# A change to a kernel

A Trainium2 kernel in raw Bass. Each change is traced through the code before it is run; then its result is given, and at the end why.

## The inputs

From the reference program:

~~~python
kernel_name = 'mk_recurrent_d1_jaxref_r8_2ecb94'
~~~

The reference program's inputs, by name, type and shape:

~~~text
L0_attn_hidden_states: float32 [8, 512, 256]
L0_attn_q_a_w: float32 [192, 256]
L0_attn_q_a_ln_w: float32 [192]
L0_attn_q_b_w: float32 [3072, 192]
L0_attn_kv_a_w: float32 [128, 256]
L0_attn_kv_a_ln_w: float32 [64]
L0_attn_kv_b_w: float32 [4096, 64]
L0_attn_o_w: float32 [256, 2048]
L0_ffn_w1: float32 [8, 256, 1024]
L0_ffn_b1: float32 [8, 1024]
L0_ffn_w2: float32 [8, 1024, 256]
L0_ffn_b2: float32 [8, 256]
~~~

## The kernel

This version passes the check below. Parts that the changes do not touch are left out, as marked.

~~~python
from contextlib import ExitStack
import numpy as np
import concourse.bass as bass
from concourse import mybir
FP32 = mybir.dt.float32
FP32R = mybir.dt.float32r
FP16 = mybir.dt.float16
ALU = mybir.AluOpType
ACT = mybir.ActivationFunctionType
P = 128
BATCH, SEQ, DIM = 8, 512, 256
TOKENS = BATCH * SEQ
HEADS, NOPE, ROPE, VDIM = 16, 128, 64, 128
QK = NOPE + ROPE
Q_LORA, KV_LORA = 192, 64
EXPERTS, FF = 8, 1024
CAP = SEQ // EXPERTS
# ... lines 18 to 20 left out
TILES = SEQ // P
KD = DIM // P
GROUPS = 4
GH = HEADS // GROUPS
HW = KV_LORA + ROPE
GW = GH * HW
LATENT = Q_LORA + KV_LORA + ROPE
# ... lines 28 to 40 stand in the diff
NEG = -3.0e38
def fp(ap):
    return ap.bitcast(FP32)
def build(nc, x, q_a_w, q_a_ln, q_b_w, kv_a_w, kv_a_ln, kv_b_w, o_w, w1, b1, w2, b2, cos_t, sin_t, out):
    z_dram = nc.dram_tensor("z_scratch", [TOKENS, DIM], FP32, kind="Internal").ap()
    xt_dram = nc.dram_tensor("xt_scratch", [P, 2, KD, TOKENS], FP32, kind="Internal").ap()
    ctx = ExitStack()
    with ctx:
        def sb(name, shape, dt=FP32, where=ctx):
            return where.enter_context(nc.sbuf_tensor(name, shape, dt))
# ... lines 51 to 57 stand in the diff
            wq_h=sb("wq_h", [P, 2, HEADS * HW], FP32R),
            wq_l=sb("wq_l", [P, 2, HEADS * HW], FP32R),
            wo_h=sb("wo_h", [P, HEADS // 2, DIM], FP32R),
            wo_l=sb("wo_l", [P, HEADS // 2, DIM], FP32R),
            b1t=sb("b1t", [P, EXPERTS * FT]),
        )
        with ExitStack() as two:
            xt_h = two.enter_context(nc.sbuf_tensor("xt_h", [P, KD, TOKENS], FP32R))
            xt_l = two.enter_context(nc.sbuf_tensor("xt_l", [P, KD, TOKENS], FP32R))
# ... lines 67 to 73 stand in the diff
            )
            with ExitStack() as own:
# ... lines 76 to 82 stand in the diff
            w2, b2):
    assert BATCH == PAIRS
    def sb(name, shape, dt=FP32):
# ... lines 86 to 92 stand in the diff
    mean_var = sb("mean_var", [P, TILES, 2])
    rstd = sb("rstd", [P, TILES])
    wa_in = sb("wa_in", [P, 3, DIM])
    b1_in = sb("b1_in", [EXPERTS * FT, P])
# ... lines 97 to 110 left out
    s_const = sem("constants_made")
# ... lines 112 to 135 left out
    def steps(engine, step, between=None):
# ... lines 137 to 145 left out
    with nc.Block() as block:
        @block.sync
        def _(sp):
            def step(b, odd, last):
# ... lines 150 to 157 left out
                sp.dma_start(wo_in[:, odd], o_rows[:, :, bass.ds(b * 2 * VDIM, 2 * VDIM)]).then_inc(s_w[odd], 16)
            steps(sp, step)
# ... lines 160 to 177 stand in the diff
                pool.tensor_scalar(rstd[:], mean_var[:, :, 1], LN_EPS, None, ALU.add).then_inc(s_eps, 1)
                pool.wait_ge(s_eps, b + 1)
                pool.tensor_tensor(rstd[:], rstd[:], minus_half[:, 0:TILES], ALU.pow).then_inc(s_rstd, 1)
# ... lines 181 to 183 left out
                pool.tensor_tensor(w, w, kv_ln[:, :].unsqueeze(1).to_broadcast([P, 4, KV_LORA]),
                                   ALU.mult).then_inc(s_gain, 1)
            steps(pool, step)
        @block.scalar
        def _(act):
# ... lines 189 to 200 left out
            for dst, src in small:
                act.dma_start(dst, src).then_inc(s_small, 16)
            act.wait_ge(s_small, 16 * SMALL)
            def step(b, odd, last):
# ... lines 205 to 209 left out
                for k in range(KD):
                    act.wait_ge(s_tr, KD * b + k + 1)
                    act.copy(xt_h[:, k, bass.ds(b * SEQ, SEQ)], norm_bank[odd][k][:, :]).then_inc(s_hi, 1)
# ... lines 213 to 215 left out
            def down():
                for k in range(KD):
                    act.wait_ge(s_job, k + 1)
                    act.copy(keep["wa_h"][:, k, :], down_bank(k)[:, 0:LATENT]).then_inc(s_job_hi, 1)
            steps(act, step, down)
        @block.vector
        def _(dve):
# ... lines 223 to 235 left out
            def step(b, odd, last):
# ... lines 237 to 254 left out
                for k in range(KD):
                    dve.wait_ge(s_hi, KD * b + k + 1)
                    dve.tensor_tensor(xt_l[:, k, bass.ds(b * SEQ, SEQ)], norm_bank[odd][k][:, :],
                                      fp(xt_h[:, k, bass.ds(b * SEQ, SEQ)]), ALU.subtract).then_inc(s_lo, 1)
# ... lines 259 to 262 left out
            def down():
# ... lines 264 to 267 left out
                dve.wait_ge(s_job, KD + 1)
                dve.tensor_copy(keep["b1t"][:, :], down_bank(KD)[:, 0:EXPERTS * FT]).then_inc(s_job_free, 1)
# ... lines 270 to 273 left out
        def _(pe):
            def step(b, odd, last):
# ... lines 276 to 278 left out
                if last:
                    pe.wait_ge(s_job_free, KD + 1)
# ... lines 281 to 296 left out
                for k in range(KD):
                    pe.wait_ge(s_lo, KD * b + k + 1)
# ... lines 299 to 308 left out
            def down():
                pe.wait_ge(s_small, 16 * SMALL)
                pe.wait_ge(s_query_free, 2 + BATCH - 2)
                for k in range(KD):
                    if k == 1:
                        pe.wait_ge(s_wot, 1 + BATCH - 1)
                    for i, rows in enumerate((P, P, ROPE)):
                        ins = pe.transpose(down_bank(k)[:, i * P:i * P + rows], wa_in[0:rows, i, k * P:(k + 1) * P],
                                           ident[0:rows, 0:rows])
                    ins.then_inc(s_job, 1)
# ... lines 319 to 332 stand in the diff
    act_h = sb("act_h", [P, 4, CAP * BATCH], FP32R)
    act_l = sb("act_l", [P, 4, CAP * BATCH], FP32R)
    z = sb("z", [P, TILES, DIM])
    up = bank[0:4]
# ... lines 337 to 342 stand in the diff
    s_w1s = sem("w1_split")
    s_w2s = sem("w2_split")
# ... lines 345 to 349 left out
    s_z = sem("z_ready")
# ... lines 351 to 354 left out
    with nc.Block() as block:
        @block.sync
        def _(sp):
            sp.wait_ge(s_w1, 16)
            sp.dma_start(w1_in[:, 1], w1_rows[:, 1]).then_inc(s_w1, 16)
            sp.wait_ge(s_w2s, FT)
            sp.dma_start(w2_in[:, :, :], w2_rows[:, 1]).then_inc(s_w2, 16)
            sp.sem_inc(s_zst, 32)
            def load(e):
                sp.wait_ge(s_w1, 16 * (e + 2))
                sp.wait_ge(s_w1s, FT * (e + 1))
                sp.dma_start(w1_in[:, bass.ds(e % 2, 1)].rearrange("p o k f -> p (o k) f"),
                             w1_rows[:, bass.ds((e + 2) % EXPERTS, 1)].rearrange("p e k f -> p (e k) f")) \
                    .then_inc(s_w1, 16)
# ... lines 369 to 390 stand in the diff
            return w1_in[:, bass.ds(e % 2, 1), :, k * P:(k + 1) * P]
        @block.scalar
        def _(act):
            def split_w1(e, k):
                act.wait_ge(s_w1, 16 * (e + 1))
                act.copy(w1_tile(w1_h, k).unsqueeze(1), w1_loaded(e, k)).then_inc(s_w1h, 1)
            def split_w2(loads, k):
                act.wait_ge(s_w2, 16 * loads)
                act.copy(w2_h[:, k, :], w2_in[:, k, :]).then_inc(s_w2h, 1)
# ... lines 400 to 404 left out
            with act.Fori(0, EXPERTS) as e:
                for k in range(FT + LAG + 1):
                    if k < FT:
                        act.wait_ge(s_up, FT * e + k + 1)
                        act.wait_ge(s_act, FT * e + k + 1)
                        act.activation(gelu[:, k % 2, :], up[k % 4][:, :], ACT.Gelu,
                                       bias=keep["b1t"][:, bass.ds(e * FT + k, 1)]).then_inc(s_gelu, 1)
# ... lines 412 to 416 left out
        def _(dve):
# ... lines 418 to 421 left out
            def split_w2(done, k):
                dve.wait_ge(s_w2h, done + k + 1)
# ... lines 424 to 426 left out
            dve.sem_inc(s_z, TILES)
            for k in range(FT):
# ... lines 429 to 435 stand in the diff
                        dve.wait_ge(s_gelu, 4 + FT * e + k + 1)
                        dve.wait_ge(s_down, FT * e + k + 1)
                        dve.tensor_copy(act_h[:, k % 4, :], gelu[:, k % 2, :]).then_inc(s_act_h, 1)
                        dve.wait_ge(s_act_h, FT * e + k + 1)
                        dve.tensor_tensor(act_l[:, k % 4, :], gelu[:, k % 2, :], fp(act_h[:, k % 4, :]),
                                          ALU.subtract).then_inc(s_act, 1)
                        split_w1(e + 1, k)
                    if k > LAG:
# ... lines 444 to 452 stand in the diff
            x_h = xt_h[:, :, :].rearrange("p k (b s) -> p k b s", s=SEQ)
            x_l = xt_l[:, :, :].rearrange("p k (b s) -> p k b s", s=SEQ)
            with pe.Fori(0, EXPERTS) as e:
                for k in range(FT + LAG):
                    if k < FT:
                        pe.wait_ge(s_w1s, FT * e + k + 1)
                        pe.wait_ge(s_gelu, FT * e + k + 1)
                        ps = up[k % 4][:, :].rearrange("p (b c) -> p b c", c=CAP)
# ... lines 461 to 467 left out
                    if k >= LAG:
# ... lines 469 to 471 left out
                        if j == 0:
                            pe.wait_ge(s_z, TILES * (e + 1))
# ... lines 474 to 481 left out
def attend(nc, own, bank, keep, xt_dram, z_dram, x, cos_t, sin_t, out):
    def sb(name, shape, dt=FP32):
# ... lines 484 to 492 stand in the diff
    q_lat = sb("q_lat", [P, 2, 2 * P])
    keys = sb("keys", [P, 2, HW])
    turn = sb("turn", [P, 2, 2, ROPE])
    qlt_h = sb("qlt_h", [P, 2, SEQ], FP32R)
# ... lines 497 to 500 left out
    q_tok = sb("q_tok", [P, TILES, GH, HW])
    q_turn = sb("q_turn", [P, 2, GH, ROPE])
# ... lines 503 to 515 left out
    x_res = sb("x_res", [P, TILES, DIM])
    gate = sb("gate", [P, TILES, DIM])
    tanh = sb("tanh", [P, TILES, DIM])
    result = sb("result", [P, TILES, DIM])
# ... lines 520 to 526 stand in the diff
    s_stored = sem("result_stored")
    s_projected = sem("output_projected")
# ... lines 529 to 539 left out
    s_work = sem("work_bank_ready")
    s_work_hi = sem("work_bank_copied_by_scalar")
    s_work_free = sem("work_bank_free")
# ... lines 543 to 547 left out
    s_qturn = sem("query_rotation_products_ready")
    s_qtok = sem("queries_turned")
    s_passed = sem("waits_passed")
    NEXT = [("latent", 0), ("latent", 1), ("flip", 0), ("latent", 2), ("flip", 1), ("latent", 3), ("flip", 2),
            ("flip", 3)] + [("query", (0, t)) for t in range(TILES)] + [("queryT", (0, j)) for j in range(GH)]
    plan = {step: ("mixedT", j) for j, step in enumerate(MIXED_TURN_STEPS)}
    for g in range(1, GROUPS):
        for steps, kind in ((QUERY_STEPS[g - 1], "query"), (QUERY_TURN_STEPS[g - 1], "queryT")):
            for i, step in enumerate(steps):
                assert step not in plan
                plan[step] = (kind, (g, i))
# ... lines 559 to 607 stand in the diff
            def latent(job, done, t):
                pool.wait_ge(s_work_hi, job + 1)
                pool.sem_inc(s_passed, 1)
                pool.tensor_scalar(rms[:, t % 2, :], mean_sq[:, t % 2, :], RMS_EPS, None, ALU.add).then_inc(s_eps, 1)
# ... lines 612 to 655 stand in the diff
                                   scale=float(Q_LORA) ** -0.5, accum_out=mean_sq[:, at % 2, 0:1])
                    ins = act.activation(q_lat[:, at % 2, Q_LORA:], ps[:, Q_LORA:Q_LORA + KV_LORA], ACT.Square,
                                         scale=float(KV_LORA) ** -0.5, accum_out=mean_sq[:, at % 2, 1:2])
                elif kind == "flip":
                    cols = slice(at * P, (at + 1) * P)
                    act.copy(qlt_h[:, :, cols], ps[:, 0:2 * P].rearrange("p (a c) -> p a c", a=2))
                    ins = act.copy(keyt_h[:, bass.ds(par, 1), cols], ps[:, 2 * P:3 * P].unsqueeze(1))
                elif kind == "query":
                    g, t = at
                    ins = act.copy(q_tok[:, t, :, :], ps[:, :].rearrange("p (h f) -> p h f", h=GH))
                elif kind == "queryT":
                    g, j = at
                    ins = act.copy(qt_h[:, g % 2, j, :], ps[:, :])
                else:
                    ins = act.copy(mt_h[:, at, :], ps[:, :])
# ... lines 671 to 678 stand in the diff
                        act.wait_ge(s_turned, 4 + UNITS * b + u + 1)
                        act.wait_ge(s_mix, UNITS * b + u + 1)
# ... lines 681 to 684 left out
                    if s < UNITS:
                        act.wait_ge(s_scores_free, 2 + UNITS * b + s + 1)
                        act.wait_ge(s_turned, UNITS * b + s + 1)
                        act.activation(probs[:, s % 4, 0:keys_of(s)], scores[:, s % 2, 0:keys_of(s)], ACT.Exp,
                                       scale=-1.0, bias=neg_max[:, s % 2:s % 2 + 1],
                                       accum_out=sums[:, s // TILES % 2, s % TILES:s % TILES + 1]) \
# ... lines 691 to 706 stand in the diff
                    dve.wait_ge(s_split, lat_done + t + 1)
                    dve.tensor_scalar(q_lat[:, t % 2, 0:Q_LORA], raw[:, t % 2, 0:Q_LORA], rms[:, t % 2, 0:1], None, ALU.mult)
                    dve.tensor_scalar(q_lat[:, t % 2, Q_LORA:], raw[:, t % 2, P:Q_LORA], rms[:, t % 2, 0:1], None, ALU.mult)
                    dve.tensor_scalar(keys[:, t % 2, 0:KV_LORA], raw[:, t % 2, Q_LORA:Q_LORA + KV_LORA],
                                      rms[:, t % 2, 1:2], None, ALU.mult)
                    src = raw[:, t % 2, Q_LORA + KV_LORA:]
                    dve.tensor_tensor(turn[:, t % 2, 0, :], src, cos[:, t, :], ALU.mult)
                    dve.tensor_tensor(turn[:, t % 2, 1, :].rearrange("p (a f) -> p a f", a=2),
                                      src.rearrange("p (a f) -> p a f", a=2)[:, ::-1, :],
                                      sin[:, t, :].rearrange("p (a f) -> p a f", a=2),
                                      ALU.mult).then_inc(s_turn, 1)
                    dve.wait_ge(s_turn, lat_done + t + 1)
                    dve.tensor_tensor(keys[:, t % 2, KV_LORA:], turn[:, t % 2, 0, :], turn[:, t % 2, 1, :],
                                      ALU.add).then_inc(s_keys, 1)
                    row = bass.ds(par * TILES + t, 1)
                    src = keys[:, t % 2, 0:KV_LORA].unsqueeze(1)
                    dve.tensor_scalar(lat[:, row, 0, :], src, C_SCALE, None, ALU.mult).then_inc(s_split, 1)
                    dve.wait_ge(s_split, 1 + lat_done + t + 1)
                    dve.scalar_tensor_tensor(lat[:, row, 1, :], src, C_SCALE, lat[:, row, 0, :], ALU.mult,
                                             ALU.subtract)
                    return
                dve.wait_ge(s_work_hi, index + 1)
                if kind == "flip":
                    cols = slice(at * P, (at + 1) * P)
                    dve.tensor_tensor(qlt_l[:, cols], ps[:, 0:P], fp(qlt_h[:, 0, cols]), ALU.subtract)
                    dve.tensor_tensor(qlt_h[64:P, 1, cols], ps[64:P, P:2 * P], fp(qlt_h[64:P, 1, cols]),
                                      ALU.subtract)
                    ins = dve.tensor_tensor(keyt_l[:, bass.ds(par, 1), cols], ps[:, 2 * P:3 * P].unsqueeze(1),
                                            fp(keyt_h[:, bass.ds(par, 1), cols]), ALU.subtract)
                elif kind == "queryT":
                    g, j = at
                    ins = dve.tensor_tensor(qt_l[:, g % 2, j, :], ps[:, :], fp(qt_h[:, g % 2, j, :]), ALU.subtract)
                else:
                    ins = dve.tensor_tensor(mt_l[:, at, :], ps[:, :], fp(mt_h[:, at, :]), ALU.subtract)
                ins.then_inc(s_work_free, 1)
            dve.wait_ge(s_rope, 32)
            for free, count in ((s_scores_free, 2), (s_pt, 2), (s_mix_free, 2), (s_result, TILES),
# ... lines 744 to 756 stand in the diff
                        dve.wait_ge(s_mix, 4 + UNITS * b + TILES * (h + 1))
                        dve.wait_ge(s_inv, HEADS * b + h + 1)
                        dve.wait_ge(s_mixed, HEADS * b + h + 1)
                        dve.tensor_tensor(mixed2[:, h % 2], mix_bank[h % 2][:, :]
                                          .rearrange("p (t a c) -> p t a c", a=2, c=KV_LORA),
                                          inv_sums[:, h % 2, :].unsqueeze(2).unsqueeze(3)
                                          .to_broadcast([P, TILES, 2, KV_LORA]), ALU.mult).then_inc(s_mix_free, 1)
                    if s < UNITS:
                        N = keys_of(s)
# ... lines 766 to 786 left out
                        dve.wait_ge(s_probs, 2 + UNITS * b + TILES * (h + 1))
                        dve.reciprocal(inv_sums[:, h % 2, :], sums[:, h % 2, :]).then_inc(s_inv, 1)
# ... lines 789 to 796 stand in the diff
                    dve.tensor_tensor(result[:, t, :], out_bank[t][:, 0:DIM], gate[:, t, :],
                                      ALU.mult).then_inc(s_projected_free, 1)
# ... lines 799 to 804 stand in the diff
                n = 0
                for (a_h, a_l), (w_h, w_l) in parts:
                    for a, w in ((a_h, w_h), (a_h, w_l), (a_l, w_h)):
# ... lines 808 to 817 stand in the diff
                    cols = slice(at * P, (at + 1) * P)
                    ins = three(ps[:, 0:LATENT],
                                [((xs[:, 0, k, cols], xs[:, 1, k, cols]), (keep["wa_h"][:, k, :], keep["wa_l"][:, k, :]))
                                 for k in range(KD)])
                elif kind == "flip":
                    pe.wait_ge(s_keys, lat_done * TILES + at + 1)
                    pe.transpose(ps[:, 0:P], q_lat[:, at % 2, 0:P], ident[:, :])
                    pe.transpose(ps[:, P:2 * P], q_lat[:, at % 2, P:], ident[:, :])
# ... lines 826 to 831 stand in the diff
                             (qlt_l[:, rows], wq_h[:, 0, cols]),
                             (qlt_h[:, 1, rows], wq_h[:, 1, cols]), (qlt_h[:, 1, rows], wq_l[:, 1, cols]))
                    for i, (a, w) in enumerate(pairs):
                        ins = pe.matmul(ps[:, :], a, w, start=(i == 0), stop=(i == len(pairs) - 1))
                elif kind == "queryT":
                    g, j = at
                    if j == 0:
                        pe.wait_ge(s_qtok, 1 + q_done + TILES)
                    for t in range(TILES):
                        ins = pe.transpose(ps[:, t * P:(t + 1) * P], q_tok[:, t, j, :], ident[:, :])
                else:
                    pe.wait_ge(s_mixed, mixed_done + 2 * at + 2)
                    for t in range(TILES):
                        ins = pe.transpose(ps[:, t * P:(t + 1) * P], mixed[:, at % 2, t, :], ident[:, :])
                ins.then_inc(s_work, 1)
            pe.sem_inc(s_turned, 4)
# ... lines 848 to 861 stand in the diff
                    for j in pairs:
                        rows = slice(t * P, (t + 1) * P)
                        for i, (a, w) in enumerate(((mt_h, "wo_h"), (mt_h, "wo_l"), (mt_l, "wo_h"))):
# ... lines 865 to 867 left out
                for s in range(STEPS):
                    if s < UNITS:
# ... lines 870 to 876 stand in the diff
                        N = max(keys_of(s), 2 * P)
                        rows = slice(t * P, (t + 1) * P)
                        par = bass.ds(b % 2, 1)
                        ps = score_bank[s % 2][:, 0:N].unsqueeze(1)
                        three(ps, [((qt_h[:, g % 2, j, rows], qt_l[:, g % 2, j, rows]),
                                          (keyt_h[:, par, 0:N], keyt_l[:, par, 0:N]))]).then_inc(s_scores, 1)
# ... lines 883 to 893 left out
                    if 0 <= u < UNITS:
                        h, t = u // TILES, u % TILES
                        pe.wait_ge(s_pt, 2 + UNITS * b + u + 1)
                        if t == 0:
                            pe.wait_ge(s_mix_free, HEADS * b + h + 1)
                        for k in range(t + 1):
                            for i, pt in enumerate((pt_h, pt_l)):
                                ins = pe.matmul(mix_bank[h % 2][:, t * P:(t + 1) * P].unsqueeze(1), pt[:, u % 4, k, :],
                                                lat[:, bass.ds(b % 2 * TILES + k, 1), :, :]
                                                .rearrange("p o a c -> p o (a c)"),
                                                start=(k == 0 and i == 0), stop=(k == t and i == 1))
# ... lines 905 to 925 stand in the diff
    f32 = np.float32
    inv_freq = f32(1.0) / f32(ROPE_THETA) ** (np.arange(0, ROPE, 2, dtype=f32) / f32(ROPE))
    angle = np.outer(np.arange(SEQ, dtype=f32), inv_freq.astype(f32)).astype(f32)
    cos, sin = np.cos(angle), np.sin(angle)
# ... lines 930 to 943 left out
~~~

## The check

Each version is built for the chip and then run in the instruction-level simulator with its race detector on. The run must end, and the outputs must be finite and agree with the reference within bounds. A version can fail by a data race, a semaphore race, a deadlock, NaN or inf, wrong values, a read of memory that it has not written, or a refusal by the build. The simulator fills memory that was never written with NaN and refuses most reads of bytes that still belong to an earlier tile.

## Change 1, to the kernel above

~~~diff
--- before.py
+++ after.py
@@ -28,13 +28,13 @@
 PAIRS = HEADS // 2
 UNITS = HEADS * TILES
 FT = FF // P
-QUERY_STEPS = ((0, 2, 4, 6), (17, 19, 21, 23), (35, 37, 39, 41))
-QUERY_TURN_STEPS = ((10, 12, 14, 16), (26, 30, 32, 34), (46, 49, 50, 51))
-LATENT_DELAY = 3
-MIXED_TURN_STEPS = (20, 28, 36, 44, 55, 61, 66)
-NEXT_STEPS = ((25, ("latent", 0)), (29, ("latent", 1)), (42, ("flip", 0)), (43, ("latent", 2)), (47, ("flip", 1)),
-              (52, ("flip", 2)), (53, ("latent", 3)), (54, ("query", (0, 0))), (56, ("flip", 3)),
-              (57, ("query", (0, 1))), (59, ("query", (0, 2))), (60, ("query", (0, 3))),
+QUERY_STEPS = ((0, 1, 2, 6), (17, 19, 21, 23), (35, 38, 39, 41))
+QUERY_TURN_STEPS = ((10, 12, 14, 15), (26, 30, 32, 34), (46, 49, 50, 51))
+LATENT_DELAY = 2
+MIXED_TURN_STEPS = (22, 28, 36, 44, 55, 61, 66)
+NEXT_STEPS = ((25, ("latent", 0)), (29, ("latent", 1)), (42, ("flip", 0)), (43, ("latent", 2)),
+              (48, ("flip", 1)), (52, ("flip", 2)), (53, ("latent", 3)), (54, ("query", (0, 0))),
+              (56, ("flip", 3)), (57, ("query", (0, 1))), (59, ("query", (0, 2))), (60, ("query", (0, 3))),
               (63, ("queryT", (0, 0))), (64, ("queryT", (0, 1))), (65, ("queryT", (0, 2))), (67, ("queryT", (0, 3))))
 P_SCALE = 2.0 ** 12
 C_SCALE = 2.0 ** 8
@@ -51,7 +51,8 @@
         bank = [ctx.enter_context(nc.psum_tensor(f"bank{i}", [P, 512], FP32)) for i in range(8)]
         keep = dict(
             ident=sb("ident", [P, P]),
-            mask=sb("mask", [P, SEQ]),
+            xs=sb("xs", [P, 2, KD, SEQ], FP32R),
+            s_xs=ctx.enter_context(nc.semaphore("tokens_loaded")),
             minus_half=sb("minus_half", [P, TILES]),
             wa_h=sb("wa_h", [P, KD, LATENT], FP32R),
             wa_l=sb("wa_l", [P, KD, LATENT], FP32R),
@@ -67,7 +68,7 @@
             pre = dict(
                 w1_in=sb("w1_in", [P, 2, KD, FF], where=two),
                 w2_in=sb("w2_in", [P, FT, DIM], where=two),
-                b2_all=sb("b2_all", [P, EXPERTS, DIM], where=two),
+                b2_in=sb("b2_in", [P, 2, DIM], where=two),
                 s_w1=two.enter_context(nc.semaphore("w1_loaded")),
                 s_w2=two.enter_context(nc.semaphore("w2_loaded")),
                 s_b2=two.enter_context(nc.semaphore("b2_loaded")),
@@ -76,7 +77,7 @@
                 prepare(nc, own, bank, keep, pre, xt_h, xt_l, x, q_a_w, q_a_ln, q_b_w, kv_a_w, kv_a_ln, kv_b_w, o_w,
                         b1, w1, w2, b2)
             with ExitStack() as own:
-                experts(nc, own, bank, keep, pre, xt_h, xt_l, xt_dram, z_dram, w1, w2)
+                experts(nc, own, bank, keep, pre, xt_h, xt_l, xt_dram, z_dram, w1, w2, b2)
         with ExitStack() as own:
             attend(nc, own, bank, keep, xt_dram, z_dram, x, cos_t, sin_t, out)
 def prepare(nc, own, bank, keep, pre, xt_h, xt_l, x, q_a_w, q_a_ln, q_b_w, kv_a_w, kv_a_ln, kv_b_w, o_w, b1, w1,
@@ -86,7 +87,7 @@
         return own.enter_context(nc.sbuf_tensor(name, shape, dt))
     def sem(name):
         return own.enter_context(nc.semaphore(name))
-    ident, mask, minus_half = keep["ident"], keep["mask"], keep["minus_half"]
+    ident, minus_half = keep["ident"], keep["minus_half"]
     x_in = sb("x_in", [P, 2, TILES, DIM])
     xn = sb("xn", [P, TILES, DIM])
     stats = sb("stats", [P, TILES, 6])
@@ -160,18 +161,16 @@
             sp.dma_start(pre["w1_in"][:, 0], w1.rearrange("e (k p) f -> p e k f", p=P)[:, 0]).then_inc(pre["s_w1"], 16)
             sp.dma_start(pre["w2_in"][:, :, :], w2.rearrange("e (k p) n -> p e k n", p=P)[:, 0]) \
                 .then_inc(pre["s_w2"], 16)
-            sp.dma_start(pre["b2_all"][:, :, :], b2.unsqueeze(0).to_broadcast([P, EXPERTS, DIM])) \
-                .then_inc(pre["s_b2"], 16)
+            for e in range(2):
+                sp.dma_start(pre["b2_in"][:, e, :], b2[e, :].unsqueeze(0).to_broadcast([P, DIM])) \
+                    .then_inc(pre["s_b2"], 16)
         @block.gpsimd
         def _(pool):
             pool.memset(ident[:], 0.0).then_inc(s_const, 1)
-            pool.memset(mask[:], 0.0).then_inc(s_const, 1)
             pool.memset(minus_half[:], -0.5).then_inc(s_const, 1)
-            pool.wait_ge(s_const, 3)
+            pool.wait_ge(s_const, 2)
             pool.affine_select(out=ident[:], in_=ident[:], compare_op=ALU.not_equal, fill=1.0, base=0,
                                pattern=[[-1, P]], channel_multiplier=1).then_inc(s_const, 1)
-            pool.affine_select(out=mask[:, SEQ - P:], in_=mask[:, SEQ - P:], compare_op=ALU.is_ge, fill=NEG,
-                               base=0, pattern=[[-1, P]], channel_multiplier=1).then_inc(s_const, 1)
             def step(b, odd, last):
                 pool.wait_ge(s_var, b + 1)
                 pool.sem_inc(s_passed, 1)
@@ -319,14 +318,14 @@
                 pe.wait_ge(s_output_free, 1 + BATCH - 1)
                 pe.transpose(down_bank(KD)[:, 0:EXPERTS * FT], b1_in[:, :], ident[0:EXPERTS * FT, 0:EXPERTS * FT]) \
                     .then_inc(s_job, 1)
-            pe.wait_ge(s_const, 5)
+            pe.wait_ge(s_const, 3)
             steps(pe, step, down)
-def experts(nc, own, bank, keep, pre, xt_h, xt_l, xt_dram, z_dram, w1, w2):
+def experts(nc, own, bank, keep, pre, xt_h, xt_l, xt_dram, z_dram, w1, w2, b2):
     def sb(name, shape, dt=FP32):
         return own.enter_context(nc.sbuf_tensor(name, shape, dt))
     def sem(name):
         return own.enter_context(nc.semaphore(name))
-    w1_in, w2_in, b2_all = pre["w1_in"], pre["w2_in"], pre["b2_all"]
+    w1_in, w2_in, b2_in = pre["w1_in"], pre["w2_in"], pre["b2_in"]
     w1_h, w1_l = sb("w1_h", [P, KD, FF], FP32R), sb("w1_l", [P, KD, FF], FP32R)
     w2_h, w2_l = sb("w2_h", [P, FT, DIM], FP32R), sb("w2_l", [P, FT, DIM], FP32R)
     gelu = sb("gelu", [P, 2, CAP * BATCH])
@@ -337,6 +336,7 @@
     down = bank[4:8]
     LAG = 2
     s_w1, s_w2, s_b2 = pre["s_w1"], pre["s_w2"], pre["s_b2"]
+    s_xt_first = sem("first_tokens_stored")
     s_xt = sem("tokens_stored")
     s_w1h = sem("w1_hi_made")
     s_w2h = sem("w2_hi_made")
@@ -369,22 +369,31 @@
                 sp.wait_ge(s_w2s, FT * (e + 2))
                 sp.dma_start(w2_in[:, :, :], w2_rows[:, bass.ds((e + 2) % EXPERTS, 1)]
                              .rearrange("p e k n -> p (e k) n")).then_inc(s_w2, 16)
+            def store_tokens(b, stored):
+                for part, xt in enumerate((xt_h, xt_l)):
+                    sp.dma_start(xt_dram[:, part, :, bass.ds(b * SEQ, SEQ)], fp(xt[:, :, bass.ds(b * SEQ, SEQ)])) \
+                        .then_inc(stored, 16)
             def store(e):
-                for part, xt in enumerate((xt_h, xt_l)):
-                    sp.dma_start(xt_dram[:, part, :, bass.ds(e * SEQ, SEQ)], fp(xt[:, :, bass.ds(e * SEQ, SEQ)])) \
-                        .then_inc(s_xt, 16)
                 sp.wait_ge(s_z, TILES * (e + 2))
                 for o in range(2):
                     sp.dma_start(z_rows[o][:, bass.ds(e, 1)].rearrange("c e q d -> c (e q) d"),
                                  z[o * CAP:(o + 1) * CAP, :, :]).then_inc(s_zst, 16)
+            store_tokens(0, s_xt_first)
             with sp.Fori(0, EXPERTS - 1) as e:
                 load(e)
+                store_tokens(e + 1, s_xt)
                 store(e)
+                sp.dma_start(b2_in[:, bass.ds(e % 2, 1), :],
+                             b2[bass.ds((e + 2) % EXPERTS, 1), :].unsqueeze(0).to_broadcast([P, 1, DIM])).then_inc(s_b2, 16)
+            sp.wait_ge(s_xt_first, 32)
+            for part in range(2):
+                sp.dma_start(fp(keep["xs"][:, part, :, :]), xt_dram[:, part, :, 0:SEQ]).then_inc(keep["s_xs"], 16)
             store(EXPERTS - 1)
             sp.wait_ge(s_w1, 16 * (EXPERTS + 1))
             sp.wait_ge(s_w2, 16 * (EXPERTS + 1))
             sp.wait_ge(s_zst, 32 * (EXPERTS + 1))
-            sp.wait_ge(s_xt, 32 * EXPERTS)
+            sp.wait_ge(s_xt, 32 * (BATCH - 1))
+            sp.wait_ge(s_b2, 16 * (EXPERTS + 1))
         def w1_tile(w, k):
             return w[:, :, k * P:(k + 1) * P]
         def w1_loaded(e, k):
@@ -429,7 +438,6 @@
                 split_w1(0, k)
             for k in range(FT):
                 split_w2(0, k)
-            dve.wait_ge(s_b2, 16)
             with dve.Fori(0, EXPERTS) as e:
                 for k in range(FT + LAG + 1):
                     if k < FT:
@@ -444,9 +452,10 @@
                         split_w2(FT * (e + 1), k - LAG - 1)
                 dve.wait_ge(s_down, 4 + FT * (e + 1))
                 dve.wait_ge(s_zst, 32 * (e + 1))
+                dve.wait_ge(s_b2, 16 * (e + 2))
                 for t in range(TILES):
                     dve.tensor_tensor(z[:, t:t + 1, :], down[t][:, 0:DIM].unsqueeze(1),
-                                      b2_all[:, bass.ds(e, 1), :], ALU.add).then_inc(s_z, 1)
+                                      b2_in[:, bass.ds(e % 2, 1), :], ALU.add).then_inc(s_z, 1)
         @block.tensor
         def _(pe):
             pe.sem_inc(s_down, 4)
@@ -484,9 +493,9 @@
         return own.enter_context(nc.sbuf_tensor(name, shape, dt))
     def sem(name):
         return own.enter_context(nc.semaphore(name))
-    ident, mask = keep["ident"], keep["mask"]
+    ident, xs, s_xs = keep["ident"], keep["xs"], keep["s_xs"]
     cos, sin = sb("cos", [P, TILES, ROPE]), sb("sin", [P, TILES, ROPE])
-    xs = sb("xs", [P, 2, KD, SEQ], FP32R)
+    mask = sb("mask", [P, SEQ])
     raw = sb("raw", [P, 2, LATENT])
     mean_sq = sb("mean_sq", [P, 2, 2])
     rms = sb("rms", [P, 2, 2])
@@ -520,7 +529,7 @@
     score_bank, turned_bank, mix_bank, work_bank = bank[0:2], bank[2:4], bank[4:6], bank[6:8]
     out_bank = bank[0:4]
     s_rope = sem("rotation_tables_loaded")
-    s_xs = sem("tokens_loaded")
+    s_mask = sem("mask_made")
     s_res = sem("residual_and_gate_loaded")
     s_tanh = sem("tanh_ready")
     s_result = sem("result_ready")
@@ -559,49 +568,66 @@
     for step, job in NEXT_STEPS:
         assert step not in plan
         plan[step] = job
-    TAIL = [("mixedT", PAIRS - 1)] + [job for job in NEXT if job not in plan.values()]
-    beside = {step: (n, *plan[step]) for n, step in enumerate(sorted(plan))}
-    order = [plan[step] for step in sorted(plan)] + TAIL
-    JOBS, FIRST, TAIL_AT = len(order), len(NEXT), len(plan)
+    def jobs_of(last):
+        steps = [step for step in sorted(plan) if not (last and plan[step] in NEXT)]
+        return ({step: (n, *plan[step]) for n, step in enumerate(steps)},
+                [plan[step] for step in steps] + [("mixedT", PAIRS - 1)])
+    assert all(job in plan.values() for job in NEXT)
+    JOBS, FIRST = len(jobs_of(False)[1]), len(NEXT)
     LAG_T, LAG_M = 3, 5
     STEPS = UNITS + LAG_M + 1
     MIXED_STEPS = [TILES * h + LAG_M + 7 for h in range(HEADS - 1)] + [STEPS - 1]
     assert JOBS % 2 == 0 and FIRST % 2 == 0
     def vector_step(step):
-        return step + (LATENT_DELAY if beside[step][1] == "latent" else 1)
+        return step + (LATENT_DELAY if plan[step][0] == "latent" else 1)
     BY_SCALAR = ("latent", "query")
-    by_vector = [kind not in BY_SCALAR for kind, _ in order]
-    FIRST_FREED, FREED = sum(kind not in BY_SCALAR for kind, _ in NEXT), sum(by_vector)
+    START_BANKS = bank
+    def freed_of(jobs):
+        return sum(kind not in BY_SCALAR for kind, _ in jobs)
     def freed_first(n):
-        return sum(kind not in BY_SCALAR for kind, _ in NEXT[:n])
-    def freed(b, n):
-        return FIRST_FREED + FREED * b + sum(by_vector[:n])
-    def queries_freed(b, g, j):
-        return freed(b, 0) if g == 0 else freed(b, 1 + order.index(("queryT", (g, j))))
+        return freed_of(NEXT[:n])
+    def freed(b, n, order):
+        return freed_of(NEXT) + freed_of(jobs_of(False)[1]) * b + freed_of(order[:n])
+    def queries_freed(b, g, j, order):
+        return freed(b, 0, order) if g == 0 else freed(b, 1 + order.index(("queryT", (g, j))), order)
     def queries_done(b, g):
         return TILES * (GROUPS * b + (g - 1) % GROUPS + 1)
     def keys_of(u):
         return (u % TILES + 1) * P
+    def rotate(engine, job, done, t):
+        engine.wait_ge(s_work_hi, job + 1)
+        engine.wait_ge(s_qtok, done + t + 1)
+        src = q_tok[:, t, :, KV_LORA:]
+        engine.tensor_tensor(q_turn[:, 0], src, cos[:, t, :].unsqueeze(1).to_broadcast([P, GH, ROPE]),
+                           ALU.mult)
+        engine.tensor_tensor(q_turn[:, 1].rearrange("p h (a f) -> p h a f", a=2),
+                           src.rearrange("p h (a f) -> p h a f", a=2)[:, :, ::-1, :],
+                           sin[:, t, :].rearrange("p (a f) -> p a f", a=2).unsqueeze(1)
+                           .to_broadcast([P, GH, 2, ROPE // 2]), ALU.mult).then_inc(s_qturn, 1)
+        engine.wait_ge(s_qturn, done + t + 1)
+        engine.tensor_tensor(src, q_turn[:, 0], q_turn[:, 1], ALU.add).then_inc(s_qtok, 1)
     with nc.Block() as block:
         @block.sync
         def _(sp):
             sp.sem_inc(s_stored, 16)
-            for part in range(2):
-                sp.dma_start(fp(xs[:, part, :, :]), xt_dram[:, part, :, 0:SEQ]).then_inc(s_xs, 16)
             for table, values in ((cos, cos_t), (sin, sin_t)):
                 sp.dma_start(table[:, :, :], values.rearrange("(t p) f -> p t f", p=P)).then_inc(s_rope, 16)
-            with sp.Fori(0, BATCH) as b:
+            def batch(b, last):
                 rows = bass.ds(b * SEQ, SEQ)
                 sp.wait_ge(s_result, TILES * (b + 1))
                 sp.dma_start(x_res[:, :, :], x[rows, :].rearrange("(t p) d -> p t d", p=P)).then_inc(s_res, 16)
                 sp.dma_start(gate[:, :, :], z_dram[rows, :].rearrange("(t p) d -> p t d", p=P)).then_inc(s_res, 16)
-                sp.wait_ge(s_work, FIRST + JOBS * b)
-                for part in range(2):
-                    sp.dma_start(fp(xs[:, part, :, :]), xt_dram[:, part, :, bass.ds((b + 1) % BATCH * SEQ, SEQ)]) \
-                        .then_inc(s_xs, 16)
+                if not last:
+                    sp.wait_ge(s_work, FIRST + JOBS * b)
+                    for part in range(2):
+                        sp.dma_start(fp(xs[:, part, :, :]), xt_dram[:, part, :, bass.ds((b + 1) * SEQ, SEQ)]) \
+                            .then_inc(s_xs, 16)
                 sp.wait_ge(s_result, TILES * (b + 2))
                 sp.dma_start(out[rows, :].rearrange("(t p) d -> p t d", p=P), result[:, :, :]).then_inc(s_stored, 16)
-            sp.wait_ge(s_xs, 32 * (BATCH + 1))
+            with sp.Fori(0, BATCH - 1) as b:
+                batch(b, False)
+            batch(BATCH - 1, True)
+            sp.wait_ge(s_xs, 32 * BATCH)
             sp.wait_ge(s_stored, 16 * (BATCH + 1))
         @block.gpsimd
         def _(pool):
@@ -612,44 +638,37 @@
                 pool.wait_ge(s_eps, done + t + 1)
                 pool.tensor_tensor(rms[:, t % 2, :], rms[:, t % 2, :], keep["minus_half"][:, 0:2],
                                    ALU.pow).then_inc(s_rms, 1)
-            def query(job, done, t):
-                pool.wait_ge(s_work_hi, job + 1)
-                pool.wait_ge(s_qtok, done + t + 1)
-                src = q_tok[:, t, :, KV_LORA:]
-                pool.tensor_tensor(q_turn[:, 0], src, cos[:, t, :].unsqueeze(1).to_broadcast([P, GH, ROPE]),
-                                   ALU.mult)
-                pool.tensor_tensor(q_turn[:, 1].rearrange("p h (a f) -> p h a f", a=2),
-                                   src.rearrange("p h (a f) -> p h a f", a=2)[:, :, ::-1, :],
-                                   sin[:, t, :].rearrange("p (a f) -> p a f", a=2).unsqueeze(1)
-                                   .to_broadcast([P, GH, 2, ROPE // 2]), ALU.mult).then_inc(s_qturn, 1)
-                pool.wait_ge(s_qturn, done + t + 1)
-                pool.tensor_tensor(src, q_turn[:, 0], q_turn[:, 1], ALU.add).then_inc(s_qtok, 1)
+            pool.memset(mask[:], 0.0).then_inc(s_mask, 1)
+            pool.wait_ge(s_mask, 1)
+            pool.affine_select(out=mask[:, SEQ - P:], in_=mask[:, SEQ - P:], compare_op=ALU.is_ge, fill=NEG,
+                               base=0, pattern=[[-1, P]], channel_multiplier=1).then_inc(s_mask, 1)
             pool.sem_inc(s_qtok, 1)
-            pool.wait_ge(s_rope, 32)
             pool.sem_inc(s_mixed, 2)
             for n, (kind, at) in enumerate(NEXT):
                 if kind == "latent":
                     latent(n, 0, at)
-                elif kind == "query":
-                    query(n, 0, at[1])
-            with pool.Fori(0, BATCH) as b:
+            pool.wait_ge(s_rope, 32)
+            def batch(b, last):
+                beside, order = jobs_of(last)
                 for s in range(STEPS):
                     if s in beside:
                         n, kind, at = beside[s]
                         if kind == "latent":
                             latent(FIRST + JOBS * b + n, TILES * (b + 1), at)
                         elif kind == "query":
-                            query(FIRST + JOBS * b + n, queries_done(b, at[0]), at[1])
+                            rotate(pool, FIRST + JOBS * b + n, queries_done(b, at[0]), at[1])
                     if s in MIXED_STEPS:
                         h = MIXED_STEPS.index(s)
                         pool.wait_ge(s_mix_free, 2 + HEADS * b + h + 1)
                         pool.tensor_tensor(mixed[:, h // 2 % 2, :, h % 2 * KV_LORA:(h % 2 + 1) * KV_LORA], mixed2[:, h % 2, :, 0, :],
                                            mixed2[:, h % 2, :, 1, :], ALU.add).then_inc(s_mixed, 1)
+            with pool.Fori(0, BATCH - 1) as b:
+                batch(b, False)
+            batch(BATCH - 1, True)
         @block.scalar
         def _(act):
-            def take(index, n, kind, at, par):
+            def take(index, ps, kind, at, par):
                 act.wait_ge(s_work, index + 1)
-                ps = work_bank[n % 2]
                 if kind == "latent":
                     act.copy(raw[:, at % 2, :], ps[:, 0:LATENT])
                     act.activation(q_lat[:, at % 2, 0:Q_LORA], ps[:, 0:Q_LORA], ACT.Square,
@@ -671,8 +690,9 @@
                 ins.then_inc(s_work_hi, 1)
             act.sem_inc(s_probs, 2)
             for n, (kind, at) in enumerate(NEXT):
-                take(n, n, kind, at, 0)
-            with act.Fori(0, BATCH) as b:
+                take(n, START_BANKS[n % 8], kind, at, 0)
+            def batch(b, last):
+                beside, order = jobs_of(last)
                 for s in range(STEPS):
                     u = s - LAG_T
                     if 0 <= u < UNITS:
@@ -691,16 +711,18 @@
                             .then_inc(s_probs, 1)
                     if s in beside:
                         n, kind, at = beside[s]
-                        take(FIRST + JOBS * b + n, n, kind, at, (b + 1) % 2)
+                        take(FIRST + JOBS * b + n, work_bank[n % 2], kind, at, (b + 1) % 2)
                     if s == UNITS:
                         act.wait_ge(s_res, 32 * (b + 1))
                         act.activation(tanh[:, :, :], gate[:, :, :], ACT.Tanh, scale=0.5).then_inc(s_tanh, 1)
-                for n, (kind, at) in enumerate(TAIL, TAIL_AT):
-                    take(FIRST + JOBS * b + n, n, kind, at, None)
+                for n, (kind, at) in enumerate(order[len(beside):], len(beside)):
+                    take(FIRST + JOBS * b + n, work_bank[n % 2], kind, at, None)
+            with act.Fori(0, BATCH - 1) as b:
+                batch(b, False)
+            batch(BATCH - 1, True)
         @block.vector
         def _(dve):
-            def take(index, n, kind, at, par, lat_done):
-                ps = work_bank[n % 2]
+            def take(index, ps, kind, at, par, lat_done):
                 if kind == "latent":
                     t = at
                     dve.wait_ge(s_rms, lat_done + t + 1)
@@ -744,13 +766,17 @@
                                 (s_projected_free, TILES), (s_split, 1)):
                 dve.sem_inc(free, count)
             for n, (kind, at) in enumerate(NEXT):
-                if kind != "query":
-                    take(n, n, kind, at, 0, 0)
-            with dve.Fori(0, BATCH) as b:
+                if kind == "query":
+                    rotate(dve, n, 0, at[1])
+                else:
+                    take(n, START_BANKS[n % 8], kind, at, 0, 0)
+            dve.wait_ge(s_mask, 2)
+            def batch(b, last):
+                beside, order = jobs_of(last)
                 def beside_step(s):
                     if s in beside and beside[s][1] != "query":
                         n, kind, at = beside[s]
-                        take(FIRST + JOBS * b + n, n, kind, at, (b + 1) % 2, TILES * (b + 1))
+                        take(FIRST + JOBS * b + n, work_bank[n % 2], kind, at, (b + 1) % 2, TILES * (b + 1))
                 for s in range(STEPS):
                     if s in MIXED_STEPS:
                         h = MIXED_STEPS.index(s)
@@ -789,8 +815,8 @@
                     if s == UNITS + 2:
                         dve.wait_ge(s_tanh, b + 1)
                         dve.scalar_tensor_tensor(gate[:, :, :], tanh[:, :, :], 1.0, gate[:, :, :], ALU.add, ALU.mult)
-                for n, (kind, at) in enumerate(TAIL, TAIL_AT):
-                    take(FIRST + JOBS * b + n, n, kind, at, None, None)
+                for n, (kind, at) in enumerate(order[len(beside):], len(beside)):
+                    take(FIRST + JOBS * b + n, work_bank[n % 2], kind, at, None, None)
                 dve.wait_ge(s_stored, 16 * (b + 1))
                 for t in range(TILES):
                     dve.wait_ge(s_projected, TILES * b + t + 1)
@@ -799,6 +825,9 @@
                     dve.wait_ge(s_projected_free, TILES * (b + 1) + t + 1)
                     dve.scalar_tensor_tensor(result[:, t, :], result[:, t, :], 0.5, x_res[:, t, :], ALU.mult,
                                              ALU.add).then_inc(s_result, 1)
+            with dve.Fori(0, BATCH - 1) as b:
+                batch(b, False)
+            batch(BATCH - 1, True)
         @block.tensor
         def _(pe):
             def three(ps, parts):
@@ -808,10 +837,9 @@
                         ins = pe.matmul(ps, a, w, start=(n == 0), stop=(n == 3 * len(parts) - 1))
                         n += 1
                 return ins
-            def make(index, bank_free, n, kind, at, lat_done, q_done, mixed_done=None):
+            def make(index, bank_free, ps, kind, at, lat_done, q_done, flipped, mixed_done=None):
                 if bank_free is not None:
                     pe.wait_ge(*bank_free)
-                ps = work_bank[n % 2]
                 if kind == "latent":
                     if at == 0:
                         pe.wait_ge(s_xs, 32 * (lat_done + 1))
@@ -826,6 +854,8 @@
                     ins = pe.transpose(ps[:, 2 * P:3 * P], keys[:, at % 2, :], ident[:, :])
                 elif kind == "query":
                     g, t = at
+                    if g == 0:
+                        pe.wait_ge(s_work_free, flipped)
                     rows, cols = slice(t * P, (t + 1) * P), slice(g * GW, (g + 1) * GW)
                     wq_h, wq_l = keep["wq_h"], keep["wq_l"]
                     pairs = ((qlt_h[:, 0, rows], wq_h[:, 0, cols]), (qlt_h[:, 0, rows], wq_l[:, 0, cols]),
@@ -848,14 +878,20 @@
             pe.sem_inc(s_mix, 4)
             for n, (kind, at) in enumerate(NEXT):
                 bank_free = None
-                if n >= 2:
-                    bank_free = (s_work_hi, n - 1) if NEXT[n - 2][0] in BY_SCALAR else (s_work_free, freed_first(n - 1))
-                make(n, bank_free, n, kind, at, 0, 0)
-            with pe.Fori(0, BATCH) as b:
+                if n >= 8:
+                    bank_free = (s_work_hi, n - 7) if NEXT[n - 8][0] in BY_SCALAR else (s_work_free, freed_first(n - 7))
+                flipped = freed_first(1 + NEXT.index(("flip", at[1]))) if kind == "query" else None
+                make(n, bank_free, START_BANKS[n % 8], kind, at, 0, 0, flipped)
+            def batch(b, last):
+                beside, order = jobs_of(last)
                 def bank_free(n):
-                    if n >= 2 and not by_vector[n - 2]:
+                    if n >= 2 and order[n - 2][0] in BY_SCALAR:
                         return s_work_hi, FIRST + JOBS * b + n - 1
-                    return s_work_free, freed(b, n - 1) if n >= 1 else freed(b, 0) - 1
+                    return s_work_free, freed(b, n - 1, order) if n >= 1 else freed(b, 0, order) - 1
+                def flipped(kind, at):
+                    if kind == "query" and at[0] == 0:
+                        return freed(b, 1 + order.index(("flip", at[1])), order)
+                    return None
                 def q_done(kind, at):
                     return queries_done(b, at[0]) if kind == "queryT" else None
                 def project(t, pairs):
@@ -870,7 +906,7 @@
                         h, t = s // TILES, s % TILES
                         g, j = h // GH, h % GH
                         if t == 0:
-                            pe.wait_ge(s_work_free, queries_freed(b, g, j))
+                            pe.wait_ge(s_work_free, queries_freed(b, g, j, order))
                         if s < 2:
                             pe.wait_ge(s_projected_free, TILES * b + s + 1)
                         pe.wait_ge(s_scores_free, UNITS * b + s + 1)
@@ -905,21 +941,25 @@
                         ins.then_inc(s_mix, 1)
                     if s in beside:
                         n, kind, at = beside[s]
-                        make(FIRST + JOBS * b + n, bank_free(n), n, kind, at, b + 1, q_done(kind, at), 2 + HEADS * b)
+                        make(FIRST + JOBS * b + n, bank_free(n), work_bank[n % 2], kind, at, b + 1, q_done(kind, at),
+                             flipped(kind, at), 2 + HEADS * b)
                     t = s - (STEPS - TILES)
                     if t >= 0:
                         if t == 0:
-                            pe.wait_ge(s_work_free, freed(b, 1 + order.index(("mixedT", PAIRS - 3))))
+                            pe.wait_ge(s_work_free, freed(b, 1 + order.index(("mixedT", PAIRS - 3)), order))
                         pe.wait_ge((s_scores_free, s_pt)[t // 2], 2 + UNITS * (b + 1) - 1 + t % 2)
                         project(t, range(PAIRS - 2))
-                for n, (kind, at) in enumerate(TAIL, TAIL_AT):
-                    make(FIRST + JOBS * b + n, bank_free(n), n, kind, at, None, q_done(kind, at), 2 + HEADS * b)
-                pe.wait_ge(s_work_free, freed(b, TAIL_AT))
+                for n, (kind, at) in enumerate(order[len(beside):], len(beside)):
+                    make(FIRST + JOBS * b + n, bank_free(n), work_bank[n % 2], kind, at, None, None, None, 2 + HEADS * b)
+                pe.wait_ge(s_work_free, freed(b, len(order) - 1, order))
                 for t in range(TILES):
                     project(t, [PAIRS - 2])
-                pe.wait_ge(s_work_free, freed(b, TAIL_AT + 1))
+                pe.wait_ge(s_work_free, freed(b, len(order), order))
                 for t in range(TILES):
                     project(t, [PAIRS - 1]).then_inc(s_projected, 1)
+            with pe.Fori(0, BATCH - 1) as b:
+                batch(b, False)
+            batch(BATCH - 1, True)
 _INS = ["L0_attn_hidden_states", "L0_attn_q_a_w", "L0_attn_q_a_ln_w", "L0_attn_q_b_w", "L0_attn_kv_a_w",
         "L0_attn_kv_a_ln_w", "L0_attn_kv_b_w", "L0_attn_o_w", "L0_ffn_w1", "L0_ffn_b1", "L0_ffn_w2", "L0_ffn_b2"]
 def rope_tables():
~~~

### Trace

1. Hunks in order:
- Step tables and `LATENT_DELAY` change.
- `xs` and `s_xs` move to `keep`; `mask` moves to `attend`.
- `b2_all` becomes the two-slot `b2_in`, loaded on `s_b2`; `experts` receives `b2`.
- `s_const` goes from 5 increments to 3.
- `experts` gains `s_xt_first`, `store_tokens`, the first `xs` load and per-expert `b2` loads.
- `attend` gains `s_mask`, `jobs_of(last)`, `START_BANKS = bank`, and `rotate`, run by vector at the start and by pool later.
- A `flipped` wait is added on the tensor engine, and every engine gets a peeled last batch.

2. Space. `xs` is 2·2·512·4 = 8192 B per partition, `mask` 2048, `b2_all` 8192, `b2_in` 2048. During prepare and experts: +8192 − 2048 − 8192 + 2048 = 0. In `attend` both moved tensors are live before and after, so the sum is again unchanged.

3. `s_const`: two memsets give 2, `wait_ge(s_const, 2)`, the select gives 3, and `pe.wait_ge(s_const, 3)` matches. Other waits on it, if any, are in left-out lines.

4. Could `b2_in` be read early or overwritten early? Two loads in prepare bring 32.
- Vector, e=0, waits 16·2 = 32: both loads complete. It then brings `s_z` to 4+4 = 8.
- Sync, e=0, `store(0)` waits `s_z` 8, so slot 0 is consumed, then loads b2[2] into slot 0 (48).
- Vector, e=1, waits 48 and reads slot 1, b2[1]. Sync, e=1, waits `s_z` 12, loads b2[3] into slot 1 (64).
- Vector, e=7, waits 144 = 16·9; the issues are 2+7 = 9. Slot 1 holds b2[7], from e=5.

After the first pair only one load is in flight, so a partial count cannot stand in. Sync never needs a later vector trip before issuing the load that trip waits for, so there is no cycle. The source view [1,1,256] broadcasts to [P,1,256].

5. Tokens. `store_tokens(0, s_xt_first)` gives 32; `wait_ge(s_xt_first, 32)` precedes the DRAM read into `xs`. The Trainium skill's DMA page requires exactly such a completion wait. The other seven batches give 224 = `32 * (BATCH - 1)`, waited before `xt_h` is released. The `xs` load may cross the block end, but `xs` and `s_xs` live in `keep`, and the tensor engine waits `32 * (lat_done + 1)` = 32. Batches 0 to 6 add 32 each, to 256 = 32·BATCH. The reload in batch b waits `s_work` ≥ 16 + JOBS·b, hence after every matmul that read the old tokens.

6. Mask. Pool memset gives 1, it waits 1, the select gives 2; `dve.wait_ge(s_mask, 2)` stands before the first batch. The lines that read the mask are left out; the name is now bound inside `attend`.

7. Start jobs over eight banks: 0 to 7 are latent0, latent1, flip0, latent2, flip1, latent3, flip2, flip3; 8 to 11 are queries; 12 to 15 are queryT. Reuse at n≥8: job 8 waits `s_work_hi` 1 (latent0); job 10 waits `s_work_free` 1 (flip0); job 11 `s_work_hi` 4; job 12 `s_work_free` 2; job 13 `s_work_hi` 6; job 15 `s_work_free` 4. Each names the previous user of its bank.

8. With bank waits gone from jobs 2 to 7, is any SBUF slot exposed? Latent2 (job 3) overwrites `raw[0]` and `q_lat[0]`. Scalar waits `s_work` 4, so flip0 has completed, and flip0 waited `s_keys` 1, which follows vector's reads of `raw[0]` and `rms[0]`. Latent3 stands the same way behind flip1. Queries read `qlt_h` and `qlt_l`: query t waits `freed_first(1 + index(flip t))`, 1 to 4, which vector increments after its in-place write.

9. Handover to batch 0. Score 0 goes to bank 0, last used by query job 8. `queries_freed(0,0,0)` is 8: all queryT copies read by vector, behind scalar's in-order copies of jobs 8 to 15. Thus banks 0 to 7 are drained. Batch job 0 in bank 6 waits 7 (job 14), and job 1 in bank 7 waits 8.

10. `rotate` on vector. Job 8 waits `s_work_hi` 9 and `s_qtok` 1, met only by pool's `sem_inc(s_qtok, 1)`. Both products precede `s_qturn` 1, waited before the add; `s_qtok` becomes 2. After four tiles it is 5, what queryT needs. Pool's first batch rotation has done = 4 and waits `s_qtok` 5, so `q_turn` changes owner only after vector's last add, and `s_qturn` continues from 4. Increments by two engines are therefore ordered. `cos` and `sin` are covered by `dve.wait_ge(s_rope, 32)`. The operands have at most three free dims, as does vector's existing `mixed2` product; all of `rotate`'s are in SBUF from partition 0.

11. Schedule. Queries 0,1,2,6 / 17,19,21,23 / 35,38,39,41; turns 10,12,14,15 / 26,30,32,34 / 46,49,50,51; mixed 22,28,36,44,55,61,66; sixteen NEXT steps. No step repeats; 47 + 1 = 48 jobs, even. Sorted order keeps queryT(1,3) at 15 before query(2,0) at 17, and query(3,3) at 41 before flip0 at 42. Slot order for latents holds: flip0 42, latent2 43; flip1 48, latent3 53. QueryT(1,0) at 10 precedes its use at 16, queryT(3,0) at 46 precedes 48, and queryT(2,2) at 32 precedes 40.

12. Can the tighter delay deadlock? Flip3 at 56 needs vector's latent3 at 55, which needs pool and scalar at step 53 only. Flip2 at 52 needs 45. Job 51 needs vector's step 50 (job 49). All point backwards. Steps 43 and 44 both land on vector step 45; latent does not increment `s_work_free`, so either order leaves the count sound. The dispatch line using `vector_step` is left out.

13. Mixed buffers. Pool's write of head 2j+4 at step 8j+28 waits vector's `s_mix_free` of that step. Vector has by then taken mixedT j at 23, 29, 37, 45, 56, 62, against 28, 36, 44, 52, 60, 68. MixedT0 at 22 follows pool's step 16.

14. Last batch. Non-last batches contribute a fixed count, and `freed(b, n, order)` uses the short order only for the current one. Job 0 follows queryT(0,3) and mixedT7, both vector's, so `freed − 1` is right. Projection waits `len(order) - 1` for pair 6 and `len(order)` for pair 7. No query with g = 0 remains, so `flipped` gives None. `s_xs` ends at 256, `s_stored` at 144.

15. Weighing: no fault is found in printed lines. The riskiest new access is the first score write into bank 0 after start jobs spread over all banks; `pe.wait_ge(s_work_free, queries_freed(b, g, j, order))` closes it. Some doubt stays with unseen readers of the mask and the vector dispatch. The forecast is a pass.

Verdict before the run: it passes the check (chance of passing: 85 in 100).

### Result

The version passed the check.

## Why change 1 passed

A near version failed with a data race:

~~~text
RaceCondition: Single-core race (core 0)
READ(qlt_h) without proper synchronization with prior op WRITE(qlt_h) which is Activation instruction #276, but this READ is only synchronized with Activation instructions through #275.
Prior Instruction I-2091 : ACT TensorCopy wait:S[work_bank_ready]>=7 out=[dt.float32r@qlt_h_set+256:[[1024, 128], [512, 2], [1, 128]]] in=[dt.float32@bank6_set:[[512, 128], [1, 256]]] 
[cut]
~~~

From that version to this one (the hunks that bear on the fault; 3 others are left out):

~~~diff
--- before.py
+++ after.py
@@ -838,5 +838,5 @@
                         n += 1
                 return ins
-            def make(index, bank_free, ps, kind, at, lat_done, q_done, mixed_done=None):
+            def make(index, bank_free, ps, kind, at, lat_done, q_done, flipped, mixed_done=None):
                 if bank_free is not None:
                     pe.wait_ge(*bank_free)
@@ -855,4 +855,6 @@
                 elif kind == "query":
                     g, t = at
+                    if g == 0:
+                        pe.wait_ge(s_work_free, flipped)
                     rows, cols = slice(t * P, (t + 1) * P), slice(g * GW, (g + 1) * GW)
                     wq_h, wq_l = keep["wq_h"], keep["wq_l"]
@@ -879,5 +881,6 @@
                 if n >= 8:
                     bank_free = (s_work_hi, n - 7) if NEXT[n - 8][0] in BY_SCALAR else (s_work_free, freed_first(n - 7))
-                make(n, bank_free, START_BANKS[n % 8], kind, at, 0, 0)
+                flipped = freed_first(1 + NEXT.index(("flip", at[1]))) if kind == "query" else None
+                make(n, bank_free, START_BANKS[n % 8], kind, at, 0, 0, flipped)
             def batch(b, last):
                 beside, order = jobs_of(last)
~~~

The weakest place is the start sequence over `START_BANKS`, where a query matmul reads `qlt_h` columns that a flip has just written.

Flip2 is job 6: scalar waits `s_work` for 7 and copies bank 6 into `qlt_h` columns 256 to 383. These are the wait, bank and offset in the message. Query (0, 2), job 10, reads those columns. The message does not name the reader, so this pairing is likely.

Without the added wait, job 10 waits only for its bank: `s_work_free` at 1, which is flip0. Earlier, job 7 waited `s_keys` for 4, which covers scalar's work through latent3. The next scalar instruction is flip2's copy, which fits "only synchronized ... through #275".

The old kernel gave job n the bank of job n-2. Its job 9 waited for flip3's release, `s_work_free` at 4, so the bank wait also protected the data. Eight banks removed that cover.

`pe.wait_ge(s_work_free, flipped)` restores it. For query (0, 2) `flipped` is 3, and vector's third release follows both scalar's copy and its own residual writes.

The deciding rule comes from the message, the code and the skill's architecture page: engines run independently, so a read needs a semaphore path from its writer. A bank release is that path only where it follows the write; flip0's, for which job 10 waits, does not.

On a chip. No chip run of this version is shown, and a pass in the simulator leaves that open.

The trace in hindsight. The forecast was right. Step 8 decided it: it asked what the lost bank waits had protected and closed query t with `freed_first(1 + index(flip t))`, values 1 to 4, which recount correctly. Step 7's waits (1, 1, 4, 2, 6, 4 for the jobs it lists) also hold. Step 15 ranked bank 0's handover above the `qlt_h` read, while the near run shows the latter as the fragile one. The mask readers and the `vector_step` dispatch rested on left-out lines; the pass settles both for the simulator.

To carry over. When a job queue is spread over more PSUM banks, list which SBUF writes the old bank-release waits also ordered, and check that some wait still orders each later matmul operand after its last writer.
